# A change to a kernel

A Trainium2 kernel in raw Bass. Each change is traced through the code before it is run; then its result is given, and at the end why.

## The inputs

From the reference program:

~~~python
kernel_name = 'mk_dlrm_tower_d1_rec_r8_7f6306'
~~~

The reference program's inputs, by name, type and shape:

~~~text
r_dense_features: float32 [512, 128]
ids: int32 [512, 26]
tbl_0: float32 [125000, 128]
tbl_1: float32 [1000, 128]
tbl_2: float32 [12500, 128]
tbl_3: float32 [12500, 128]
tbl_4: float32 [12500, 128]
tbl_5: float32 [1250, 128]
tbl_6: float32 [1000, 128]
tbl_7: float32 [12500, 128]
tbl_8: float32 [12500, 128]
tbl_9: float32 [1250, 128]
tbl_10: float32 [12500, 128]
tbl_11: float32 [12500, 128]
tbl_12: float32 [1250, 128]
tbl_13: float32 [12500, 128]
tbl_14: float32 [1000, 128]
tbl_15: float32 [1250, 128]
tbl_16: float32 [1250, 128]
tbl_17: float32 [1250, 128]
tbl_18: float32 [1000, 128]
tbl_19: float32 [1000, 128]
tbl_20: float32 [1000, 128]
tbl_21: float32 [1000, 128]
tbl_22: float32 [1000, 128]
tbl_23: float32 [1250, 128]
tbl_24: float32 [1250, 128]
tbl_25: float32 [1250, 128]
W_top1: float32 [607, 512]
b_top1: float32 [512]
W_top2: float32 [512, 256]
b_top2: float32 [256]
W_top3: float32 [256, 1]
~~~

## The kernel

This version passes the check below.

~~~python
from contextlib import ExitStack
import concourse.bass as bass
from concourse import mybir
F32 = mybir.dt.float32
I32 = mybir.dt.int32
U32 = mybir.dt.uint32
F32R = mybir.dt.float32r
ALU = mybir.AluOpType
ACT = mybir.ActivationFunctionType
P = 128
B = 512
D = 128
F = 26
N = F + 1
TILES = B // P
H1, H2 = 512, 256
QUAD = 32
QUADS = P // QUAD
BLOCKS = P // QUADS
CHUNKS = 4
FIRST_R, LAST_R = 16, 20
REPEAT = LAST_R - FIRST_R + 1
ROWS = N + REPEAT
UNDER = [(0, 0, 4, 21, ROWS), (1, 0, 4, 16, ROWS), (2, 0, 2, 25, ROWS), (2, 2, 4, 10, ROWS), (3, 0, 4, 12, ROWS)]
OVER = [(0, 0, 4, 0, 21), (1, 0, 4, 4, 21), (2, 0, 2, 8, 21), (2, 2, 4, 21, 10), (3, 0, 4, 23, 10)]
TABLE_ROWS = [125000, 1000, 12500, 12500, 12500, 1250, 1000, 12500, 12500, 1250, 12500, 12500, 1250,
              12500, 1000, 1250, 1250, 1250, 1000, 1000, 1000, 1000, 1000, 1250, 1250, 1250]
LOOKED_UP = 11
TP = 125
SPREAD = 112
by_size = sorted(range(F), key=lambda f: TABLE_ROWS[f])
LOOKUPS = by_size[:LOOKED_UP]
GATHERED = by_size[LOOKED_UP:]
SLOT_TABLE = [None] + GATHERED + LOOKUPS
TURNED = 1 + len(GATHERED)
NBLK = [TABLE_ROWS[f] // TP for f in LOOKUPS]
MAX_BLOCKS = max(NBLK)
SIZES = sorted(set(NBLK))
RAW = 3
PARTS = 2
HOT = 16
BY_SCALAR = 2
PER_COMPARE = 4
SUMS = 4
FIRST_HOT = [sum(NBLK[:j]) for j in range(LOOKED_UP)]
BY_VECTOR = [n - BY_SCALAR for n in NBLK]
assert all(TABLE_ROWS[f] % TP == 0 for f in LOOKUPS)
PER_GROUP = 4
GROUPS = [list(range(a, a + PER_GROUP)) for a in range(0, TURNED, PER_GROUP)]
assert TURNED == FIRST_R
NG = len(GROUPS)
TURNS = [(t, g) for t in range(TILES) for g in range(NG)]
QUARTERS = H1 // P
PER_BANK = QUARTERS // 2
HALVES = 2
HALF = BLOCKS // HALVES
PAIRS = P // 2
KEEP = 2
IDS_PARTS = [(0, 1), (1, 4), (4, LOOKED_UP)]
WEIGHTS_AFTER = 6
SPREAD_OVER = 6
LAYER1 = QUARTERS * (1 + CHUNKS)
LOOK_TURNS = [(step, n) for n in range(LOOKED_UP) for step in ("look", "turn")]
TENSOR_STEPS = LOOK_TURNS + [
    ("products", 0), ("turn", 11), ("products", 1), ("products and layer1", 2), ("turn", 12), ("turn", 13),
    ("turn", 14), ("turn", 15), ("products and layer1", 3), ("layer2", 0), ("layer1", 2), ("layer2", 1),
    ("layer3", 0), ("layer2", 2), ("layer3", 1), ("layer1", 3), ("layer3", 2), ("layer2", 3), ("layer3", 3),
]
VECTOR_STEPS = [
    ("weights", 0), ("products", 0), ("turn", 11), ("products", 1), ("turn", 12), ("turn", 13), ("turn", 14),
    ("turn", 15), ("products", 2), ("products", 3), ("layer3", 0), ("layer3", 1), ("layer3", 2), ("layer3", 3),
]
SCALAR_STEPS = [
    ("products", 0), ("products", 1), ("layer1", 0), ("products", 2), ("layer1", 1), ("layer2", 0),
    ("products", 3), ("layer1", 2), ("layer2", 1), ("layer2", 2), ("layer1", 3), ("layer2", 3),
]
def product_rows():
    held = {}
    for k, c0, c1, m, rows in UNDER + OVER:
        for c in range(c0, c1):
            for n in range(rows):
                held[c, QUAD * k + n] = (n if n < N else n - N + FIRST_R, m + c - c0)
    where, seen = {}, set()
    for at, (n, m) in sorted(held.items()):
        if n != m and (min(n, m), max(n, m)) not in seen:
            seen.add((min(n, m), max(n, m)))
            where[at] = (n, m)
    assert len(seen) == N * (N - 1) // 2
    return where
def dlrm_tower(nc, dense, idx_rows, ids_look, tables, w1, w2, small, out):
    with ExitStack() as ctx:
        def sb(name, shape, dt=F32):
            return ctx.enter_context(nc.sbuf_tensor(name, shape, dt))
        def psum(name, shape):
            return ctx.enter_context(nc.psum_tensor(name, shape, F32))
        def sem(name):
            return ctx.enter_context(nc.semaphore(name))
        idx = sb("idx", [P, TILES, F], I32)
        dense_rows = sb("dense_rows", [P, TILES, D])
        vecs = sb("vecs", [P, KEEP, TURNED - 1, D])
        vecs_t = sb("vecs_t", [P, TILES, PAIRS, ROWS, 2])
        dense_t = sb("dense_t", [P, TILES, P])
        ident = sb("ident", [P, P])
        w1_sb = sb("w1_sb", [P, 2 + CHUNKS, H1])
        w2_sb = sb("w2_sb", [P, H1 // P, H2])
        small_sb = sb("small_sb", [P, 8])
        b1_col, b2_col, w3_col = small_sb[:, 0:4], small_sb[:, 4:6], small_sb[:, 6:8]
        prods = sb("prods", [P, 2, CHUNKS, P])
        h1 = sb("h1", [P, 2, H1 // P, P])
        h2 = sb("h2", [P, 2, H2 // P, P])
        ids_all = sb("ids_all", [P, LOOKED_UP, B], I32)
        row_of = sb("row_of", [P, len(SIZES), MAX_BLOCKS])
        table = sb("table", [P, RAW, MAX_BLOCKS, D])
        table_hi = sb("table_hi", [P, PARTS, MAX_BLOCKS, D], F32R)
        table_lo = sb("table_lo", [P, PARTS, MAX_BLOCKS, D], F32R)
        one_hot = sb("one_hot", [P, HOT, B], F32R)
        distance = sb("distance", [P, BY_SCALAR, B])
        one = sb("one", [P, 1])
        warm = sb("warm", [P, 1])
        y_sb = distance[0:1, 0, :]
        turned = [psum(f"turned{i}", [P, PER_GROUP, P]) for i in range(2)]
        gram = [psum(f"gram{i}", [P, HALVES, 512]) for i in range(2)]
        gram_cols = [g[:, :, 0:N * HALF].rearrange("p h (m b) -> p h m b", b=HALF) for g in gram]
        looked_up = [g[:, h, :] for h in range(HALVES) for g in gram]
        h1_ps = [psum(f"h1_ps{i}", [P, H1 // P, P]) for i in range(2)]
        h2_ps = [turned[o][:, 0, :] for o in range(2)]
        y_ps = gram[0][0:1, 0, 0:P]
        rows_ps = h1_ps[1][:, 2, 0:len(SIZES) * MAX_BLOCKS].rearrange("p (i c) -> p i c", c=MAX_BLOCKS)
        idx_in = sem("idx_in")
        dense_in = sem("dense_in")
        w_in = sem("w_in")
        ids_in = [sem(f"ids_in{i}") for i in range(len(IDS_PARTS))]
        table_in = [sem(f"table_in{i}") for i in range(RAW)]
        rows_ok = sem("rows_ok")
        hi_ok = sem("hi_ok")
        lo_ok = sem("lo_ok")
        rows_ps_ok = sem("rows_ps_ok")
        one_ok = sem("one_ok")
        hot_dve = sem("hot_dve")
        hot_act = sem("hot_act")
        distance_ok = sem("distance_ok")
        hot_used = sem("hot_used")
        look_out = sem("look_out")
        gathered = [[sem(f"gathered{t}_{g}") for g in range(NG)] for t in range(TILES)]
        ident_zero = sem("ident_zero")
        ident_ok = sem("ident_ok")
        w_dense_ok = sem("w_dense_ok")
        turned_ok = sem("turned_ok")
        slots_act = sem("slots_act")
        slots_dve = sem("slots_dve")
        gram_ok = sem("gram_ok")
        prods_dve = sem("prods_dve")
        prods_act = sem("prods_act")
        h1_ok = sem("h1_ok")
        h1_out = sem("h1_out")
        h2_ok = sem("h2_ok")
        h2_out = sem("h2_out")
        y_ok = sem("y_ok")
        y_out = sem("y_out")
        stored = sem("stored")
        BY_ENGINE = (QUADS // 2) * (len(UNDER) + len(OVER))
        def looked(j):
            return FIRST_HOT[j] + NBLK[j]
        def outs(first, n):
            return sum(2 if i % NG == 0 else 1 for i in range(first, n + 1))
        def turn_is_out(engine, n):
            if n < LOOKED_UP:
                engine.wait_ge(slots_act, outs(0, n))
            else:
                engine.wait_ge(slots_dve, outs(LOOKED_UP, n))
        def load_table(engine, j):
            f = LOOKUPS[j]
            rows = tables[f].rearrange("(p c) d -> p c d", p=TP)
            if j >= RAW:
                engine.wait_ge(lo_ok, j - RAW + 1)
            for a, b in [(0, SPREAD), (SPREAD, TP)]:
                engine.dma_start(table[a:b, j % RAW, 0:NBLK[j], :], rows[a:b]).then_inc(table_in[j % RAW], 16)
        def copy_slots(engine, copy, done, n):
            t, g = TURNS[n]
            engine.wait_ge(turned_ok, n + 1)
            slots = GROUPS[g]
            src = turned[n % 2][:].rearrange("d s (r x) -> d s r x", x=2)
            if g == 0:
                copy(dense_t[:, t, :], turned[n % 2][:, 0, :]).then_inc(done, 1)
            copy(vecs_t[:, t, :, slots[0]:slots[-1] + 1, :].rearrange("d r s x -> d s r x"),
                 src[:, 0:len(slots)]).then_inc(done, 1)
        def copy_products(engine, copy, done, t, quads):
            engine.wait_ge(gram_ok, t + 1)
            if t >= 2:
                engine.wait_ge(h1_ok, 2 * (t - 1))
            def move(q, k, c0, c1, m, rows):
                src = gram_cols[t % 2][QUAD * q:QUAD * q + rows, :, m:m + c1 - c0, :]
                dst = prods[QUAD * k:QUAD * k + rows, t % 2, c0:c1, QUAD * q:QUAD * (q + 1)]
                return copy(dst.rearrange("p c (h b) -> p c h b", h=HALVES), src.rearrange("p h c b -> p c h b"))
            for q in quads:
                for part in UNDER:
                    move(q, *part).then_inc(done, 1)
            for i, q in enumerate(quads):
                for n, part in enumerate(OVER):
                    engine.wait_ge(done, BY_ENGINE * t + len(UNDER) * i + n + 1)
                    move(q, *part).then_inc(done, 1)
        block = ctx.enter_context(nc.Block())
        @block.sync
        def _(sp):
            def load_ids(i):
                a, b = IDS_PARTS[i]
                sp.dma_start(ids_all[:, a:b, :].rearrange("p j b -> p (j b)"),
                             ids_look[0:1, a * B:b * B].to_broadcast([P, (b - a) * B])).then_inc(ids_in[i], 16)
            sp.dma_start(idx[:], idx_rows).then_inc(idx_in, 16)
            load_ids(0)
            sp.dma_start(dense_rows[:], dense).then_inc(dense_in, 16)
            load_table(sp, 1)
            load_ids(1)
            load_table(sp, 2)
            load_ids(2)
            for j in range(3, LOOKED_UP):
                load_table(sp, j)
                if j == WEIGHTS_AFTER:
                    sp.dma_start(w1_sb[:], w1).then_inc(w_in, 16)
                    sp.dma_start(w2_sb[:], w2).then_inc(w_in, 16)
                    sp.dma_start(small_sb[:], small).then_inc(w_in, 16)
            sp.wait_ge(y_out, TILES)
            sp.dma_start(out.rearrange("b o -> o b"), y_sb).then_inc(stored, 16)
            sp.wait_ge(stored, 16)
        @block.gpsimd
        def _(pool):
            def gather(t, g):
                if t >= KEEP:
                    pool.wait_ge(turned_ok, NG * (t - KEEP) + g + 1)
                for s in GROUPS[g]:
                    if s:
                        f = SLOT_TABLE[s]
                        nc.gpsimd.indirect_dma_start(
                            out=vecs[:, t % KEEP, s - 1, :], out_offset=None, in_=tables[f],
                            in_offset=bass.IndirectOffsetOnAxis(
                                ap=idx[:, t, f:f + 1].bitcast(U32), axis=0),
                        ).then_inc(gathered[t][g], 16)
            for i, nb in enumerate(SIZES):
                nc.gpsimd.iota(row_of[:, i, 0:nb], pattern=[[1, nb]], base=0, channel_multiplier=nb,
                               allow_small_or_imprecise_dtypes=True).then_inc(rows_ok, 1)
            nc.gpsimd.memset(ident[:], 0.0).then_inc(ident_zero, 1)
            pool.wait_ge(ident_zero, 1)
            nc.gpsimd.affine_select(out=ident[:], in_=ident[:], compare_op=ALU.not_equal, fill=1.0, base=0,
                                    pattern=[[-1, P]], channel_multiplier=1).then_inc(ident_ok, 1)
            pool.wait_ge(idx_in, 16)
            for t, g in TURNS:
                gather(t, g)
        @block.tensor
        def _(pe):
            def layer1(t, n):
                o, c = divmod(n, 1 + CHUNKS)
                if n == 0:
                    pe.wait_ge(prods_dve, BY_ENGINE * (t + 1))
                    pe.wait_ge(prods_act, BY_ENGINE * (t + 1))
                    if t == 0:
                        pe.wait_ge(w_in, 48)
                        pe.wait_ge(w_dense_ok, 1)
                if n % (LAYER1 // 2) == 0 and t >= 1:
                    pe.wait_ge(h1_out, QUARTERS * (t - 1) + o + PER_BANK)
                cols = slice(o * P, (o + 1) * P)
                to = h1_ps[o // PER_BANK][:, o % PER_BANK, :]
                if c == 0:
                    nc.tensor.matmul(to, w1_sb[:, 0, cols], dense_t[:, t, :], start=True, stop=False)
                elif n % (LAYER1 // 2) < LAYER1 // 2 - 1:
                    nc.tensor.matmul(to, w1_sb[:, 1 + c, cols], prods[:, t % 2, c - 1, :], start=False,
                                     stop=(c == CHUNKS))
                else:
                    nc.tensor.matmul(to, w1_sb[:, 1 + c, cols], prods[:, t % 2, c - 1, :], start=False,
                                     stop=True).then_inc(h1_ok, 1)
            def mlp1(t):
                for n in range(LAYER1):
                    layer1(t, n)
            def mlp2(t):
                if t >= 1:
                    pe.wait_ge(h2_out, 2 * t)
                for half in range(2):
                    for o in range(H2 // P):
                        for c in range(PER_BANK * half, PER_BANK * (half + 1)):
                            if o == 0:
                                pe.wait_ge(h1_out, QUARTERS * t + c + 1)
                            mm = nc.tensor.matmul(h2_ps[o], w2_sb[:, c, o * P:(o + 1) * P], h1[:, t % 2, c, :],
                                                  start=(c == 0), stop=(c == H1 // P - 1))
                        if half == 1:
                            mm.then_inc(h2_ok, 1)
            def mlp3(t):
                if t == 0:
                    pe.wait_ge(prods_dve, BY_ENGINE * 3)
                    pe.wait_ge(prods_act, BY_ENGINE * 3)
                if t >= 1:
                    pe.wait_ge(y_out, t)
                for c in range(H2 // P):
                    pe.wait_ge(h2_out, 2 * t + c + 1)
                    mm = nc.tensor.matmul(y_ps, w3_col[:, c:c + 1], h2[:, t % 2, c, :],
                                          start=(c == 0), stop=(c == H2 // P - 1))
                mm.then_inc(y_ok, 1)
            def turn(n):
                t, g = TURNS[n]
                slots = GROUPS[g]
                if n == 0:
                    pe.wait_ge(ident_ok, 1)
                    pe.wait_ge(dense_in, 16)
                pe.wait_ge(gathered[t][g], 16 * sum(s > 0 for s in slots))
                if n >= 2:
                    turn_is_out(pe, n - 2)
                for i, s in enumerate(slots):
                    mm = nc.tensor.transpose(turned[n % 2][:, i, :],
                                             vecs[:, t % KEEP, s - 1, :] if s else dense_rows[:, t, :], ident[:])
                mm.then_inc(turned_ok, 1)
            def look_up(j):
                if j >= SUMS:
                    pe.wait_ge(look_out, j - SUMS + 1)
                pe.wait_ge(hi_ok, j + 1)
                for c in range(NBLK[j]):
                    k = FIRST_HOT[j] + c
                    if c < BY_VECTOR[j]:
                        pe.wait_ge(hot_dve, sum(BY_VECTOR[:j]) + c + 1)
                    else:
                        pe.wait_ge(hot_act, BY_SCALAR * j + c - BY_VECTOR[j] + 1)
                    nc.tensor.matmul(looked_up[j % SUMS], table_hi[0:TP, j % PARTS, c, :], one_hot[0:TP, k % HOT, :],
                                     start=(c == 0), stop=False)
                pe.wait_ge(lo_ok, j + 1)
                for c in range(NBLK[j]):
                    k = FIRST_HOT[j] + c
                    nc.tensor.matmul(looked_up[j % SUMS], table_lo[0:TP, j % PARTS, c, :], one_hot[0:TP, k % HOT, :],
                                     start=False, stop=(c == NBLK[j] - 1)).then_inc(hot_used, 1)
            def products(t, layer1_of=None):
                turn_is_out(pe, min(NG * (t + 1), LOOKED_UP) - 1)
                turn_is_out(pe, NG * (t + 1) - 1)
                if t == 0:
                    pe.wait_ge(look_out, LOOKED_UP)
                if t >= 2:
                    pe.wait_ge(prods_dve, BY_ENGINE * (t - 1))
                    pe.wait_ge(prods_act, BY_ENGINE * (t - 1))
                for blk in range(BLOCKS):
                    for q in range(QUADS):
                        r = QUAD * q + blk
                        x = vecs_t[:, t, r // 2, :, r % 2]
                        mm = nc.tensor.matmul(
                            gram_cols[t % 2][QUAD * q:QUAD * q + ROWS, blk // HALF, :, blk % HALF],
                            x[:, 0:ROWS], x[:, 0:N], start=True, stop=True)
                        done = QUADS * blk + q + 1
                        if layer1_of is not None and done % SPREAD_OVER == 0 and done // SPREAD_OVER <= LAYER1:
                            layer1(layer1_of, done // SPREAD_OVER - 1)
                mm.then_inc(gram_ok, 1)
            for step, i in TENSOR_STEPS:
                if step == "turn":
                    turn(i)
                elif step == "look":
                    look_up(i)
                elif step == "products":
                    products(i)
                elif step == "products and layer1":
                    products(i, i - 2)
                elif step == "layer1":
                    mlp1(i)
                elif step == "layer2":
                    mlp2(i)
                else:
                    mlp3(i)
        @block.vector
        def _(dve):
            def copy_y(t):
                dve.wait_ge(y_ok, t + 1)
                nc.vector.tensor_copy(y_sb[:, t * P:(t + 1) * P], y_ps).then_inc(y_out, 1)
            def make_one_hot(j):
                for i, (a, b) in enumerate(IDS_PARTS):
                    if j == a:
                        dve.wait_ge(ids_in[i], 16)
                c = 0
                while c < BY_VECTOR[j]:
                    k = FIRST_HOT[j] + c
                    n = min(PER_COMPARE, BY_VECTOR[j] - c, HOT - k % HOT)
                    if k + n > HOT:
                        dve.wait_ge(hot_used, k + n - HOT)
                    nc.vector.tensor_tensor(
                        one_hot[0:TP, k % HOT:k % HOT + n, :], ids_all[0:TP, j:j + 1, :].to_broadcast([TP, n, B]),
                        rows_ps[0:TP, SIZES.index(NBLK[j]), c:c + n].unsqueeze(2).to_broadcast([TP, n, B]),
                        ALU.is_equal).then_inc(hot_dve, n)
                    c += n
            def split_table(j):
                dve.wait_ge(hi_ok, j + 1)
                if j >= PARTS:
                    dve.wait_ge(hot_used, looked(j - PARTS))
                nc.vector.tensor_tensor(table_lo[0:TP, j % PARTS, 0:NBLK[j], :], table[0:TP, j % RAW, 0:NBLK[j], :],
                                        table_hi[0:TP, j % PARTS, 0:NBLK[j], :].bitcast(F32),
                                        ALU.subtract).then_inc(lo_ok, 1)
            nc.vector.memset(one[:], 1.0).then_inc(one_ok, 1)
            dve.wait_ge(rows_ok, len(SIZES))
            for i, nb in enumerate(SIZES):
                nc.vector.tensor_copy(rows_ps[0:TP, i, 0:nb], row_of[0:TP, i, 0:nb]).then_inc(rows_ps_ok, 1)
            dve.wait_ge(rows_ps_ok, len(SIZES))
            for j in range(LOOKED_UP):
                make_one_hot(j)
                split_table(j)
            for step, i in VECTOR_STEPS:
                if step == "turn":
                    copy_slots(dve, nc.vector.tensor_copy, slots_dve, i)
                elif step == "products":
                    copy_products(dve, nc.vector.tensor_copy, prods_dve, i, [0, 1])
                elif step == "weights":
                    dve.wait_ge(w_in, 48)
                    nc.vector.tensor_tensor(w1_sb[:, 0, :], w1_sb[:, 0, :], w1_sb[:, 1, :], ALU.add)\
                        .then_inc(w_dense_ok, 1)
                else:
                    copy_y(i)
        @block.scalar
        def _(act):
            def relu1(t):
                if t == 0:
                    act.wait_ge(w_in, 48)
                if t >= 2:
                    act.wait_ge(h2_ok, 2 * (t - 1))
                for o in range(H1 // P):
                    if o % PER_BANK == 0:
                        act.wait_ge(h1_ok, 2 * t + o // PER_BANK + 1)
                    nc.scalar.activation(h1[:, t % 2, o, :], h1_ps[o // PER_BANK][:, o % PER_BANK, :], ACT.Relu,
                                         bias=b1_col[:, o:o + 1]).then_inc(h1_out, 1)
            def relu2(t):
                if t >= 2:
                    act.wait_ge(y_ok, t - 1)
                for o in range(H2 // P):
                    act.wait_ge(h2_ok, 2 * t + o + 1)
                    nc.scalar.activation(h2[:, t % 2, o, :], h2_ps[o], ACT.Relu,
                                         bias=b2_col[:, o:o + 1]).then_inc(h2_out, 1)
            def table_hi_part(j):
                act.wait_ge(table_in[j % RAW], 32 * (j // RAW + 1))
                if j >= PARTS:
                    act.wait_ge(hot_used, looked(j - PARTS))
                nc.scalar.copy(table_hi[0:TP, j % PARTS, 0:NBLK[j], :], table[0:TP, j % RAW, 0:NBLK[j], :])\
                    .then_inc(hi_ok, 1)
            def slots_of_lookup(j):
                act.wait_ge(hot_used, looked(j))
                s = TURNED + j
                again = s + N - FIRST_R if s <= LAST_R else s
                slots = vecs_t[:, :, :, s:again + 1:N - FIRST_R, :].rearrange("p t r s x -> p s (t r) x")
                sums = looked_up[j % SUMS].rearrange("p (s r x) -> p s r x", s=1, x=2)
                nc.scalar.copy(slots, sums.to_broadcast(slots.shape)).then_inc(look_out, 1)
            def make_one_hot_blocks(j):
                if j == 0:
                    act.wait_ge(rows_ok, len(SIZES))
                for i, (a, b) in enumerate(IDS_PARTS):
                    if j == a:
                        act.wait_ge(ids_in[i], 16)
                for i in range(BY_SCALAR):
                    c = BY_VECTOR[j] + i
                    if j:
                        act.wait_ge(hot_act, BY_SCALAR * (j - 1) + i + 1)
                    at = row_of[0:TP, SIZES.index(NBLK[j]), c:c + 1]
                    nc.scalar.activation(distance[0:TP, i, :], ids_all[0:TP, j, :], ACT.Square, bias=at,
                                         scale=-1.0).then_inc(distance_ok, 1)
                for i in range(BY_SCALAR):
                    k = FIRST_HOT[j] + BY_VECTOR[j] + i
                    act.wait_ge(distance_ok, BY_SCALAR * j + i + 1)
                    if k >= HOT:
                        act.wait_ge(hot_used, k - HOT + 1)
                    nc.scalar.activation(one_hot[0:TP, k % HOT, :], distance[0:TP, i, :], ACT.Relu, bias=one[0:TP],
                                         scale=-1.0).then_inc(hot_act, 1)
            act.wait_ge(one_ok, 1)
            nc.scalar.activation(warm[:], one[:], ACT.Relu)
            load_table(act, 0)
            make_one_hot_blocks(0)
            for j in range(PARTS):
                table_hi_part(j)
            make_one_hot_blocks(1)
            for j in range(LOOKED_UP):
                slots_of_lookup(j)
                if j + PARTS < LOOKED_UP:
                    table_hi_part(j + PARTS)
                    make_one_hot_blocks(j + PARTS)
                copy_slots(act, nc.scalar.copy, slots_act, j)
            for step, t in SCALAR_STEPS:
                if step == "products":
                    copy_products(act, nc.scalar.copy, prods_act, t, [2, 3])
                elif step == "layer1":
                    relu1(t)
                else:
                    relu2(t)
def kernel(**inputs):
    import numpy as np
    import concourse.bacc as bacc
    from concourse.bass_utils import run_bass_kernel_spmd
    nc = bacc.Bacc("TRN2", target_bir_lowering=False, num_devices=1)
    arrays = {}
    def given(name, a):
        a = np.ascontiguousarray(a)
        arrays[name] = a
        return nc.dram_tensor(name, a.shape, mybir.dt.from_np(a.dtype), kind="ExternalInput").ap()
    w = np.asarray(inputs["W_top1"])
    w1 = np.zeros((P, 2 + CHUNKS, H1), w.dtype)
    w1[:, 0] = w[0:D]
    w1[:, 1] = w[w.shape[0] - D:]
    number = {}
    for n in range(N):
        for m in range(n + 1, N):
            number[n, m] = len(number)
    feature = [0] + [1 + f for f in SLOT_TABLE[1:]]
    for (c, p), pair in product_rows().items():
        w1[p, 2 + c] = w[D + number[tuple(sorted(feature[s] for s in pair))]]
    w2 = np.asarray(inputs["W_top2"]).reshape(H1 // P, P, H2).transpose(1, 0, 2)
    cols = [np.asarray(inputs[k]).reshape(-1, P).T for k in ("b_top1", "b_top2", "W_top3")]
    ids = np.asarray(inputs["ids"])
    dense = given("dense", np.asarray(inputs["r_dense_features"]).reshape(TILES, P, D).transpose(1, 0, 2))
    idx_rows = given("idx_rows", ids.reshape(TILES, P, F).transpose(1, 0, 2))
    ids_look = given("ids_look", ids.T[LOOKUPS].reshape(1, LOOKED_UP * B))
    tables = [given(f"tbl_{f}", inputs[f"tbl_{f}"]) for f in range(F)]
    w1 = given("w1", w1)
    w2 = given("w2", w2)
    small = given("small", np.concatenate(cols, axis=1))
    out = nc.dram_tensor("y", (B, 1), F32, kind="ExternalOutput").ap()
    dlrm_tower(nc, dense, idx_rows, ids_look, tables, w1, w2, small, out)
    r = run_bass_kernel_spmd(nc, [arrays], core_ids=[0])
    return r.results[0]["y"]
~~~

## The check

Each version is built for the chip and then run in the instruction-level simulator with its race detector on. The run must end, and the outputs must be finite and agree with the reference within bounds. A version can fail by a data race, a semaphore race, a deadlock, NaN or inf, wrong values, a read of memory that it has not written, or a refusal by the build. The simulator fills memory that was never written with NaN and refuses most reads of bytes that still belong to an earlier tile. The race detector takes semaphore waits and drains, with what follows from them, as order. Queue order serves between TensorE's matmuls and transposes, except in the row-tile case below; on another engine it does not order a compute instruction's write after an earlier compute instruction's read, whatever the distance. It also counts as data races, when nothing orders them, two engines on one PSUM bank and 32-partition quadrant, reads included; two matmuls from different row tiles of one tiling mode into one bank and quadrant; and two Pool instructions in which different Q7 cores both read or both write the same 16 partitions, the cores being counted from each operand's start partition. A wait on an engine's compute instruction covers its earlier compute instructions. Most reads of SBUF or PSUM bytes last written under another tensor's name are refused, padding included.

## Change 1, to the kernel above

~~~diff
--- before.py
+++ after.py
@@ -56,7 +56,7 @@
 HALF = BLOCKS // HALVES
 PAIRS = P // 2
 KEEP = 2
-IDS_PARTS = [(0, 1), (1, 4), (4, LOOKED_UP)]
+IDS_PARTS = [(1, 2), (2, 4), (4, LOOKED_UP)]
 WEIGHTS_AFTER = 6
 SPREAD_OVER = 6
 LAYER1 = QUARTERS * (1 + CHUNKS)
@@ -109,6 +109,9 @@
         h1 = sb("h1", [P, 2, H1 // P, P])
         h2 = sb("h2", [P, 2, H2 // P, P])
         ids_all = sb("ids_all", [P, LOOKED_UP, B], I32)
+        ids_row = sb("ids_row", [1, B], I32)
+        ids_row_f = sb("ids_row_f", [1, B], F32R)
+        ones = sb("ones", [1, P], F32R)
         row_of = sb("row_of", [P, len(SIZES), MAX_BLOCKS])
         table = sb("table", [P, RAW, MAX_BLOCKS, D])
         table_hi = sb("table_hi", [P, PARTS, MAX_BLOCKS, D], F32R)
@@ -125,10 +128,16 @@
         h1_ps = [psum(f"h1_ps{i}", [P, H1 // P, P]) for i in range(2)]
         h2_ps = [turned[o][:, 0, :] for o in range(2)]
         y_ps = gram[0][0:1, 0, 0:P]
+        ids_for_dve = h1_ps[0][:].rearrange("p o r -> p (o r)")
+        ids_for_act = looked_up[SUMS - 1]
         rows_ps = h1_ps[1][:, 2, 0:len(SIZES) * MAX_BLOCKS].rearrange("p (i c) -> p i c", c=MAX_BLOCKS)
         idx_in = sem("idx_in")
         dense_in = sem("dense_in")
         w_in = sem("w_in")
+        row_in = sem("row_in")
+        ones_ok = sem("ones_ok")
+        row_f_ok = sem("row_f_ok")
+        ids_ps_ok = sem("ids_ps_ok")
         ids_in = [sem(f"ids_in{i}") for i in range(len(IDS_PARTS))]
         table_in = [sem(f"table_in{i}") for i in range(RAW)]
         rows_ok = sem("rows_ok")
@@ -207,9 +216,10 @@
                 sp.dma_start(ids_all[:, a:b, :].rearrange("p j b -> p (j b)"),
                              ids_look[0:1, a * B:b * B].to_broadcast([P, (b - a) * B])).then_inc(ids_in[i], 16)
             sp.dma_start(idx[:], idx_rows).then_inc(idx_in, 16)
+            sp.dma_start(ids_row[:], ids_look[0:1, 0:B]).then_inc(row_in, 16)
             load_ids(0)
+            load_table(sp, 1)
             sp.dma_start(dense_rows[:], dense).then_inc(dense_in, 16)
-            load_table(sp, 1)
             load_ids(1)
             load_table(sp, 2)
             load_ids(2)
@@ -342,6 +352,10 @@
                         if layer1_of is not None and done % SPREAD_OVER == 0 and done // SPREAD_OVER <= LAYER1:
                             layer1(layer1_of, done // SPREAD_OVER - 1)
                 mm.then_inc(gram_ok, 1)
+            pe.wait_ge(ones_ok, 1)
+            pe.wait_ge(row_f_ok, 1)
+            for ids in (ids_for_dve, ids_for_act):
+                nc.tensor.matmul(ids, ones[:], ids_row_f[:], start=True, stop=True).then_inc(ids_ps_ok, 1)
             for step, i in TENSOR_STEPS:
                 if step == "turn":
                     turn(i)
@@ -366,16 +380,18 @@
                 for i, (a, b) in enumerate(IDS_PARTS):
                     if j == a:
                         dve.wait_ge(ids_in[i], 16)
+                if j == 0:
+                    dve.wait_ge(ids_ps_ok, 1)
                 c = 0
                 while c < BY_VECTOR[j]:
                     k = FIRST_HOT[j] + c
                     n = min(PER_COMPARE, BY_VECTOR[j] - c, HOT - k % HOT)
                     if k + n > HOT:
                         dve.wait_ge(hot_used, k + n - HOT)
-                    nc.vector.tensor_tensor(
-                        one_hot[0:TP, k % HOT:k % HOT + n, :], ids_all[0:TP, j:j + 1, :].to_broadcast([TP, n, B]),
-                        rows_ps[0:TP, SIZES.index(NBLK[j]), c:c + n].unsqueeze(2).to_broadcast([TP, n, B]),
-                        ALU.is_equal).then_inc(hot_dve, n)
+                    ids = ids_for_dve[0:TP, :].unsqueeze(1) if j == 0 else ids_all[0:TP, j:j + 1, :]
+                    rows = (row_of if j == 0 else rows_ps)[0:TP, SIZES.index(NBLK[j]), c:c + n].unsqueeze(2)
+                    nc.vector.tensor_tensor(one_hot[0:TP, k % HOT:k % HOT + n, :], ids.to_broadcast([TP, n, B]),
+                                            rows.to_broadcast([TP, n, B]), ALU.is_equal).then_inc(hot_dve, n)
                     c += n
             def split_table(j):
                 dve.wait_ge(hi_ok, j + 1)
@@ -385,6 +401,8 @@
                                         table_hi[0:TP, j % PARTS, 0:NBLK[j], :].bitcast(F32),
                                         ALU.subtract).then_inc(lo_ok, 1)
             nc.vector.memset(one[:], 1.0).then_inc(one_ok, 1)
+            dve.wait_ge(one_ok, 1)
+            nc.vector.tensor_copy(ones[:], one[0:1, :].to_broadcast([1, P])).then_inc(ones_ok, 1)
             dve.wait_ge(rows_ok, len(SIZES))
             for i, nb in enumerate(SIZES):
                 nc.vector.tensor_copy(rows_ps[0:TP, i, 0:nb], row_of[0:TP, i, 0:nb]).then_inc(rows_ps_ok, 1)
@@ -438,6 +456,7 @@
             def make_one_hot_blocks(j):
                 if j == 0:
                     act.wait_ge(rows_ok, len(SIZES))
+                    act.wait_ge(ids_ps_ok, 2)
                 for i, (a, b) in enumerate(IDS_PARTS):
                     if j == a:
                         act.wait_ge(ids_in[i], 16)
@@ -446,7 +465,8 @@
                     if j:
                         act.wait_ge(hot_act, BY_SCALAR * (j - 1) + i + 1)
                     at = row_of[0:TP, SIZES.index(NBLK[j]), c:c + 1]
-                    nc.scalar.activation(distance[0:TP, i, :], ids_all[0:TP, j, :], ACT.Square, bias=at,
+                    ids = ids_all[0:TP, j, :] if j else ids_for_act[0:TP, :]
+                    nc.scalar.activation(distance[0:TP, i, :], ids, ACT.Square, bias=at,
                                          scale=-1.0).then_inc(distance_ok, 1)
                 for i in range(BY_SCALAR):
                     k = FIRST_HOT[j] + BY_VECTOR[j] + i
@@ -458,10 +478,11 @@
             act.wait_ge(one_ok, 1)
             nc.scalar.activation(warm[:], one[:], ACT.Relu)
             load_table(act, 0)
-            make_one_hot_blocks(0)
+            act.wait_ge(row_in, 16)
+            nc.scalar.copy(ids_row_f[:], ids_row[:]).then_inc(row_f_ok, 1)
             for j in range(PARTS):
                 table_hi_part(j)
-            make_one_hot_blocks(1)
+                make_one_hot_blocks(j)
             for j in range(LOOKED_UP):
                 slots_of_lookup(j)
                 if j + PARTS < LOOKED_UP:
~~~

### Trace

1. The diff, hunk by hunk.
- `IDS_PARTS` becomes `[(1, 2), (2, 4), (4, 11)]`, touching `ids_in[0..2]` and the `ids_all` slots.
- New SBUF: `ids_row` [1,512] I32, `ids_row_f` [1,512] F32R, `ones` [1,128] F32R.
- New PSUM views: `ids_for_dve` over `h1_ps[0]`, `ids_for_act` = `looked_up[3]`. New semaphores: `row_in`, `ones_ok`, `row_f_ok`, `ids_ps_ok`.
- SP: a `ids_row` load is added; `load_table(sp, 1)` moves ahead of `dense_rows`.
- PE: two waits and two K=1 matmuls before `TENSOR_STEPS`.
- DVE: for j=0 the compare reads `ids_for_dve` and `row_of`; a copy makes `ones`.
- ACT: for j=0 it waits `ids_ps_ok` 2 and reads `ids_for_act`; it converts the ids row; `make_one_hot_blocks(0)` moves after `table_hi_part(0)`.

2. Constants. Eight tables have 1000 rows, and the next three in size have 1250. `NBLK` = 8 eight times, then 10 three times; `SIZES` = [8, 10]; `MAX_BLOCKS` = 10. `BY_VECTOR` = 6 (j<8), then 8. `FIRST_HOT` = 0, 8, 16, 24...

3. Is any `ids_all` slot read unloaded? `load_ids(0)` writes slot 1, `load_ids(1)` slots 2 and 3, `load_ids(2)` slots 4 to 10. Both DVE and ACT wait `if j == a` at j=1, 2 and 4. Slot 3 is covered by the wait at j=2. Slot 0 is never written, and both readers avoid it: `if j == 0 else ids_all...` on DVE, `ids_all[0:TP, j, :] if j else ids_for_act[0:TP, :]` on ACT. Closed. The slice length for part 0 is (2-1)*512 = 512 on both sides.

4. SBUF space, per partition in bytes. idx 416, dense_rows 2048, vecs 15360, vecs_t 4*64*32*2*4 = 65536, dense_t 2048, ident 512, w1 12288, w2 4096, small 32: running 102336. prods 4096, h1 4096, h2 2048: 112576. ids_all 22528, row_of 80: 135184. table 15360, table_hi 10240, table_lo 10240: 171024. one_hot 32768, distance 4096, one and warm 8: 207896. The new tensors add 2048+2048+512 = 4608, a one-partition tensor still costing its bytes on all partitions: 212504. The Trainium skill's SBUF page gives 224 KiB less 16 KiB of descriptor scratch, 212992. That leaves 488 bytes. If each small tensor is padded to 32 bytes, `row_of`, `one` and `warm` add 16+28+28 = 72, giving 212576, with 416 left. It fits, though a few builder-owned constants share what remains. This is a tight place, not a shown failure.

5. PSUM space. `turned` 2 banks, `gram` 4, `h1_ps` 2: eight, unchanged. `h1_ps[0]` viewed as "p (o r)" is 4*128 = 512 contiguous fp32, exactly one bank. `looked_up` runs gram0 h0, gram1 h0, gram0 h1, gram1 h1, so index 3 is the whole second bank of `gram[1]`.

6. Are the matmuls legal? `ones[:]` is [1,128] as stationary, `ids_row_f[:]` is [1,512] as moving, output [128,512] fp32: K=1, M=128, N=512, one bank each. Both operands are F32R and each is written by an engine instruction with F32R output, as `table_hi` and `table_lo` are. Both start at partition 0. No legality problem appears in the printed lines.

7. Who writes the operands first? `one` memset increments `one_ok`; DVE waits `one_ok` 1, then copies `one[0:1, :].to_broadcast([1, P])` into `ones` with `ones_ok`. The wait is needed, because DVE queue order does not make a read after write safe, and it is present. The SP load fills `ids_row` with `row_in` +16; ACT waits 16, copies to `ids_row_f`, increments `row_f_ok`. PE waits both at 1. All bytes of both rows are written before the matmuls.

8. Precision: do the ids survive F32R? Table `LOOKUPS[0]` has 1000 rows, so ids are at most 999, ten bits. The kernel splits fp32 tables into an F32R high part and a remainder, so F32R holds fewer bits than fp32. Ten bits are a small integer demand; the Trainium skill does not give the F32R width. The product with 1.0 and one term in the sum adds nothing. `row_of` holds p*8+c as fp32, so `is_equal` compares equal integers. On ACT, (row - id)^2 followed by Relu(1 - d) gives 1 or 0 exactly, as with int32 input.

9. DVE operands at j=0: `ids_for_dve` from PSUM and `row_of` from SBUF. Only one tensor input is from PSUM, so the second-PSUM-input-reads-zeros rule is respected; had `rows_ps` remained, it would have been broken. Shapes: [125,1,512] to [125,n,512], and [125,n,1] to [125,n,512]. The groups are c=0 n=4 and c=4 n=2, total 6 on `hot_dve`. At j=1, k=8, n=4 then k=12, n=2, from `rows_ps` and `ids_all`; at j=10 the same path. `row_of` is ordered by `dve.wait_ge(rows_ok, len(SIZES))` before the loop.

10. Can `ids_ps_ok` be met by the wrong increment? Only PE increments it, 1 for the DVE bank and 2 for the ACT bank. Matmuls complete in program order, so value 1 means `h1_ps[0]` is written. DVE waits 1; ACT waits 2. No race.

11. Bank sharing and overwriting of `h1_ps[0]`. The DVE reads it in `make_one_hot(0)`. The next PE writer is `layer1(0, 0)`, behind `pe.wait_ge(prods_dve, BY_ENGINE * (t + 1))`, whose increments come much later on DVE and cover those reads. No other engine touches that bank earlier: the `rows_ps` copies go to `h1_ps[1]`.

12. Overwriting of `looked_up[3]`. `look_up(3)` has j < `SUMS`, so it takes no `look_out` wait. Does anything order it behind ACT's two `Square` reads? It takes `pe.wait_ge(hi_ok, 4)`, and the fourth `hi_ok` is `table_hi_part(3)`, run after `slots_of_lookup(1)` and therefore after `make_one_hot_blocks(0)` on ACT. A wait on that instruction covers the earlier reads. Closed. Lookups 0 to 2 use the other three gram banks, so no collision occurs while ACT reads.

13. Row tiles: the K=1 matmuls might occupy a smaller row tile than K=125 or K=128. Later writes into the same banks are ordered through ACT or DVE semaphores in steps 11 and 12, so no reliance on PE queue order is left. The two new matmuls use different banks.

14. ACT reordering and deadlock. ACT: `load_table(act, 0)` has no wait at j=0, then `row_in`, then `table_hi_part(0)` needing `table_in[0]` 32 from its own two DMAs, then `rows_ok` 2 from Pool and `ids_ps_ok` 2. PE needs only `ones_ok` and `row_f_ok`, both already produced. Next `table_hi_part(1)` needs `table_in[1]` 32 from SP, which has no wait before it, and `make_one_hot_blocks(1)` waits `hot_act` 1 and 2, its own increments. Those protect `distance` slots from being rewritten early. k is 6, 7, then 14, 15, below 16, so no `hot_used` wait. DVE `split_table(0)` needs `hi_ok` 1, before the ids wait on ACT. No cycle.

15. SP reordering: `dense_rows` still increments `dense_in`, waited by `turn(0)`; `load_table(sp, 1)` writes slot 1, first use. `load_table(3)` still waits `lo_ok` 1, and that instruction waited `hi_ok` 1, so both readers of slot 0 are covered.

16. Weighing. No fault is found. The riskiest new access is the early use of `looked_up[3]`, closed by `pe.wait_ge(hi_ok, j + 1)` at j=3; the remaining doubt is the SBUF total, a few hundred bytes below the limit, and the builder's view of a K=1 F32R matmul. The forecast is that the version passes.

Verdict before the run: it passes the check (chance of passing: 86 in 100).

### Result

The version passed the check. It also gave the right result on a Trainium2 chip.

## Why change 1 passed

A near version failed with a data race:

~~~text
PsumBankConflict: PSUM bank conflict (core 0): DVE READ(h1_ps0) and the earlier Activation READ(h1_ps0) both use PSUM bank 6, partitions 0-31, and nothing orders them: the earlier instruction is Activation instruction #7 and engine DVE is only synchronized with Activation instructions through #4.
Prior Instruction I-1670 : ACT Activation out=[dt.float32@distance_set+512:[[1024, 125], [1, 512]]] in=[dt.float32@h1_ps0_set:[[512, 125], [1, 512]], dt.float32@row_of_set+7:[[20, 125], [1, 1]], -1, 0] func=ActivationFunctionType.Square  update:S[distance_ok]++1
[cut]
~~~

From that version to this one (the hunks that bear on the fault; 10 others are left out):

~~~diff
--- before.py
+++ after.py
@@ -127,16 +129,20 @@
         h2_ps = [turned[o][:, 0, :] for o in range(2)]
         y_ps = gram[0][0:1, 0, 0:P]
-        ids_ps = [ps[:].rearrange("p o r -> p (o r)") for ps in h1_ps]
+        ids_for_dve = h1_ps[0][:].rearrange("p o r -> p (o r)")
+        ids_for_act = looked_up[SUMS - 1]
+        rows_ps = h1_ps[1][:, 2, 0:len(SIZES) * MAX_BLOCKS].rearrange("p (i c) -> p i c", c=MAX_BLOCKS)
         idx_in = sem("idx_in")
         dense_in = sem("dense_in")
         w_in = sem("w_in")
-        ids_in = sem("ids_in")
-        ids_f_ok = sem("ids_f_ok")
-        spread_ok = sem("spread_ok")
-        ids_ok = sem("ids_ok")
+        row_in = sem("row_in")
+        ones_ok = sem("ones_ok")
+        row_f_ok = sem("row_f_ok")
+        ids_ps_ok = sem("ids_ps_ok")
+        ids_in = [sem(f"ids_in{i}") for i in range(len(IDS_PARTS))]
         table_in = [sem(f"table_in{i}") for i in range(RAW)]
         rows_ok = sem("rows_ok")
         hi_ok = sem("hi_ok")
         lo_ok = sem("lo_ok")
+        rows_ps_ok = sem("rows_ps_ok")
         one_ok = sem("one_ok")
         hot_dve = sem("hot_dve")
@@ -347,8 +353,8 @@
                             layer1(layer1_of, done // SPREAD_OVER - 1)
                 mm.then_inc(gram_ok, 1)
-            pe.wait_ge(spread_ok, 1)
-            pe.wait_ge(ids_f_ok, 1)
-            for j in range(2):
-                spread_ids(j)
+            pe.wait_ge(ones_ok, 1)
+            pe.wait_ge(row_f_ok, 1)
+            for ids in (ids_for_dve, ids_for_act):
+                nc.tensor.matmul(ids, ones[:], ids_row_f[:], start=True, stop=True).then_inc(ids_ps_ok, 1)
             for step, i in TENSOR_STEPS:
                 if step == "turn":
@@ -379,9 +389,8 @@
                     if k + n > HOT:
                         dve.wait_ge(hot_used, k + n - HOT)
-                    nc.vector.tensor_tensor(
-                        one_hot[0:TP, k % HOT:k % HOT + n, :],
-                        ids_ps[j % 2][0:TP, :].unsqueeze(1).to_broadcast([TP, n, B]),
-                        row_of[0:TP, SIZES.index(NBLK[j]), c:c + n].unsqueeze(2).to_broadcast([TP, n, B]),
-                        ALU.is_equal).then_inc(hot_dve, n)
+                    ids = ids_for_dve[0:TP, :].unsqueeze(1) if j == 0 else ids_all[0:TP, j:j + 1, :]
+                    rows = (row_of if j == 0 else rows_ps)[0:TP, SIZES.index(NBLK[j]), c:c + n].unsqueeze(2)
+                    nc.vector.tensor_tensor(one_hot[0:TP, k % HOT:k % HOT + n, :], ids.to_broadcast([TP, n, B]),
+                                            rows.to_broadcast([TP, n, B]), ALU.is_equal).then_inc(hot_dve, n)
                     c += n
             def split_table(j):
@@ -452,5 +466,6 @@
                         act.wait_ge(hot_act, BY_SCALAR * (j - 1) + i + 1)
                     at = row_of[0:TP, SIZES.index(NBLK[j]), c:c + 1]
-                    nc.scalar.activation(distance[0:TP, i, :], ids_ps[j % 2][0:TP, :], ACT.Square, bias=at,
+                    ids = ids_all[0:TP, j, :] if j else ids_for_act[0:TP, :]
+                    nc.scalar.activation(distance[0:TP, i, :], ids, ACT.Square, bias=at,
                                          scale=-1.0).then_inc(distance_ok, 1)
                 for i in range(BY_SCALAR):
~~~

The easiest place to break is the first id compare, where DVE and ACT both read ids that TensorE has spread into PSUM, with no semaphore between the two readers. The near version gave both the same `ids_ps[j % 2]`. Its message names a DVE read of `h1_ps0` and the Activation `Square` read of the same bank 6, partitions 0-31, unordered. The message and the check state the rule, and the PSUM page agrees: two engines on one bank and quadrant collide, even when both only read.

Here `ids_for_dve` is `h1_ps[0]` while `ids_for_act = looked_up[SUMS - 1]` is the second bank of `gram[1]`, each filled by its own matmul. `pe.wait_ge(hi_ok, j + 1)` at j=3 keeps `look_up(3)` off the ACT bank until the `Square` reads are over. From j=1 on, both engines take ids from `ids_all` in SBUF. DVE's PSUM operand is then `rows_ps` in `h1_ps[1]`, while ACT's bias comes from `row_of` in SBUF. At j=0 DVE takes `row_of`, so it never has two PSUM tensor inputs, the second of which would read as zeros.

The trace in hindsight. The forecast was right. Steps 5, 11 and 12 decided it: they place the two id copies in separate banks and order each bank's next writer. The SBUF total recounts to 212504 bytes against about 212,800, and the fourth `hi_ok` does come after `slots_of_lookup(1)`. Step 8 inferred the F32R width from the table split, and step 6 took K=1 legality from the absence of an objection. The pass and the correct chip result settle both for this kernel's ids, and the build settles the tight SBUF space.

To carry over. When a value computed into PSUM is read by both DVE and ACT with no semaphore between them, check that each reader has its own bank or its own 32-partition quadrants of it, and that the bank's next writer waits on those reads or on a compute instruction that the same engine issued after them.
